# A change to a kernel

A Trainium2 kernel in raw Bass. Each change is traced through the code before it is run; then its result is given, and at the end why.

## The inputs

From the reference program:

~~~python
kernel_name = 'mk_gnn_resnorm_d1_gnn_r8_a9337d'
_drawn_inputs = setup_inputs
def setup_inputs(seed: int=0):
    np.random.seed(seed)
    _w = jnp.asarray
    def _rec_inputs():
        import jax
        import jax.numpy as jnp
        _gk = jax.random.key(seed)
        x = -0.000202 + 1 * jax.random.normal(jax.random.fold_in(_gk, 1), (12500, 64), jnp.float32)
        _s = jax.random.randint(jax.random.fold_in(_gk, 2), (100000,), 0, 12500, jnp.int32)
        _d = jax.random.randint(jax.random.fold_in(_gk, 3), (100000,), 0, 12500, jnp.int32)
        _loop = jnp.arange(12500, dtype=jnp.int32)
        src = jnp.concatenate([_s, _d, _loop])
        dst = jnp.concatenate([_d, _s, _loop])
        _o = jnp.argsort(dst, stable=True)
        src = src[_o]
        dst = dst[_o]
        edge_attr_16 = -5.3897e-05 + 0.999841 * jax.random.normal(jax.random.fold_in(_gk, 11), (212500, 16), jnp.float32)
        return (x, src, dst, edge_attr_16)
    x, src, dst, edge_attr_16 = _rec_inputs()
    def _L0_gnn_setup():
        import jax, jax.numpy as jnp
        import numpy as np
        N, E, D, ED, H, O = (12500, 200000, 64, 16, 64, 64)
        key = jax.random.key(seed)
        ks = jax.random.split(key, 8)
        fan_in = 2 * D + ED
        s = 1.0 / np.sqrt(fan_in)
        return {'x': jax.random.normal(ks[0], (N, D), dtype=jnp.float32), 'edge_attr': jax.random.normal(ks[1], (E, ED), dtype=jnp.float32), 'edge_index': jax.random.randint(ks[2], (2, E), 0, N, dtype=jnp.int32), 'W1': jax.random.normal(ks[3], (fan_in, H), dtype=jnp.float32) * s, 'b1': jnp.zeros((H,), dtype=jnp.float32), 'W2': jax.random.normal(ks[4], (2 * H + ED, H), dtype=jnp.float32) * s, 'b2': jnp.zeros((H,), dtype=jnp.float32), 'W3': jax.random.normal(ks[5], (2 * H + ED, O), dtype=jnp.float32) * s, 'b3': jnp.zeros((O,), dtype=jnp.float32)}
    _L0_gnn_all = _L0_gnn_setup()
    _L0_gnn_in = {k: v for k, v in _L0_gnn_all.items() if k in ('W1', 'b1', 'W2', 'b2', 'W3', 'b3')}
    del _L0_gnn_all
    return {'x': x, 'src': src, 'dst': dst, 'edge_attr_16': edge_attr_16, 'L0_gnn_W1': _L0_gnn_in['W1'], 'L0_gnn_b1': _L0_gnn_in['b1'], 'L0_gnn_W2': _L0_gnn_in['W2'], 'L0_gnn_b2': _L0_gnn_in['b2'], 'L0_gnn_W3': _L0_gnn_in['W3'], 'L0_gnn_b3': _L0_gnn_in['b3']}
def setup_inputs(seed=0):
    import zlib
    import numpy as np
    out = dict(_drawn_inputs(seed))
    spreads = {'L0_gnn_b1': (0.0, 0.1), 'L0_gnn_b2': (0.0, 0.577), 'L0_gnn_b3': (0.0, 0.8)}
    factors = {}
    for name, (base, spread) in spreads.items():
        noise = np.random.default_rng([zlib.crc32(name.encode()), seed]).standard_normal(out[name].shape)
        drawn = base * np.exp(spread * noise) if base else spread * noise
        out[name] = jnp.asarray(drawn.astype(out[name].dtype))
    for name, factor in factors.items():
        out[name] = (out[name] * factor).astype(out[name].dtype)
    return out
~~~

## The kernel

This version passes the check below. Parts that the changes do not touch are left out, as marked.

~~~python
import concourse.bass as bass
from concourse import mybir
from contextlib import ExitStack
def gnn_kernel(nc, x, src, dst, edge_attr, weights, out):
    fp32 = mybir.dt.float32
    bf16 = mybir.dt.bfloat16
    fp16 = mybir.dt.float16
    fp8 = mybir.dt.float8e4
    i32 = mybir.dt.int32
    u8 = mybir.dt.uint8
    ALU = mybir.AluOpType
    ACT = mybir.ActivationFunctionType
    X = mybir.AxisListType.X
    N, D = x.shape
    E, ED = edge_attr.shape
    P = nc.NUM_PARTITIONS
    LAYERS = len(weights)
    L = 125
    TILES = N // L
    T = 4
    B = T * L
    BATCHES = TILES // T
    W = 5
    CHUNKS = B // W
    ALL_CHUNKS = N // W
    KEYS = TILES * W
    COLS = KEYS + W
    assert TILES * L == N and CHUNKS == TILES and BATCHES * T == TILES
    FAR = 125
    DENSE = B - FAR
    NEAR = 5
    GW = DENSE // NEAR
    BUILDS = DENSE // W
    PIECES = 5
    SPAN = BATCHES // PIECES
    RUN = L // SPAN
    PIECE = BUILDS // RUN
    LISTS = PIECES * PIECE
    assert PIECES * SPAN == BATCHES and RUN * SPAN == L and PIECE * RUN == BUILDS
    COLUMNS = (TILES + 1) * DENSE
    BLOCK = -(-COLUMNS // 4) * 4
    PIECE_AT = [0, 16, 24, 32, 40]
    WORDS = TILES * DENSE // 2
    PAUSES = [0, 6, 12]
    QUARTERS = [0, 24, 50, 74, TILES]
    J = 11
    FJ = 18
    ROWS = [0, 112, L]
    PER_BATCH = NEAR + 1
    GROUPS = BATCHES * PER_BATCH
    GROUP_CHUNKS = GW // W
    GROUP = P * J
    FAR_GROUP = P * FJ
    STEPS = E // P
    TABLE = -(-(STEPS + 1) // 4) * 4
    TABLE_Q = TABLE // 4
    BANK = 512
    assert TABLE_Q <= BANK and COLS <= BANK and E % P and NEAR * GROUP_CHUNKS * W == DENSE
    PARTS = 3
    EXACT = 87.0
    ROUND = 12582912.0
    EPS = 1e-5
    DMA = 16
    LOWS = 5
    KEY_RING = 6
    RING = 4
    BUILD = 5
    AROWS = 3 * ED + 1
    OWN = D + AROWS
    UNIT = 10
    UNITS = TILES // UNIT
    SUM_AFTER = [1, 3, 4, 6, 8, 9]
    MASK_AT = [BUILDS * u // UNITS + 5 for u in SUM_AFTER]
    GATHERS = [FJ * k // NEAR for k in range(NEAR + 1)]
    assert BUILDS % LOWS == 0 and len(SUM_AFTER) == PER_BATCH and MASK_AT[-1] < BUILDS
    S = D + ED + 1
    rows_d = [nc.dram_tensor(f"rows_{n}", (BATCHES, L, T, D), fp32).ap() for n in range(1, LAYERS)]
    feats = [x] + [nc.dram_tensor(f"feats_{n}", (N, D), fp32).ap() for n in range(1, LAYERS)]
    counts = nc.dram_tensor("counts", (BATCHES, L, WORDS), bf16).ap()
    parts_d = [nc.dram_tensor(f"parts_{n}", (N, PARTS * D), bf16).ap() for n in range(LAYERS)]
    attr_sums = nc.dram_tensor("attr_sums", (BATCHES, AROWS, B), fp32).ap()
    starts_d = nc.dram_tensor("starts", (L * LISTS,), fp32).ap()
    far_starts_d = nc.dram_tensor("far_starts", (BATCHES,), fp32).ap()
    slow_acc = nc.dram_tensor("slow_acc", (N, S), fp32).ap()
    ctx = ExitStack()
    with ctx:
        def sb(name, shape, dt=fp32):
            return ctx.enter_context(nc.sbuf_tensor(name, shape, dt))
        def sem(name):
            return ctx.enter_context(nc.semaphore(name))
        parts_flat = sb("parts", [P, 2 * TILES * PARTS * D], bf16)
        parts = parts_flat[:, :].rearrange("p (k t a d) -> p k t a d", k=2, t=TILES, a=PARTS)
        blocks_flat = sb("blocks", [P, 2 * BLOCK], fp8)
        blocks = blocks_flat[:, :].rearrange("p (k c) -> p k c", k=2)[:, :, 0:COLUMNS].rearrange("p k (t s) -> p k t s", s=DENSE)
        block_words = blocks_flat[:, :].bitcast(bf16).rearrange("p (k c) -> p k c", k=2)
        block_codes = blocks_flat[:, :].bitcast(u8).rearrange("p (k c) -> p k c", k=2)[:, :, TILES * DENSE:COLUMNS]
        SLOT = T * PARTS * D
# ... lines 98 to 109 left out
        attr_stage = sb("attr_stage", [P, RING, FJ * ED])
# ... lines 111 to 136 left out
        flag_rows = sb("flag_rows", [L, 6])
        bad = sb("bad", [1, 1], i32)
        assert KEY_RING * COLS >= 4 * T * D
        x_rows = is_key_flat[0:L, 0:4 * T * D].bitcast(fp32).rearrange(
            "p (k t d) -> p k t d", k=2, t=T)
        cursor = [BLOCK]
        def early(width, dt, rows=L):
            at = cursor[0]
            cursor[0] += width * 4
            assert cursor[0] <= 2 * BLOCK
            return blocks_flat[0:rows, at:at + width * 4].bitcast(dt)
        dst_w = early((LISTS + 1) * 2 * P, i32).rearrange("p (k e) -> p k e", e=2 * P)
        src_w = early(LISTS * 2 * P, i32).rearrange("p (k e) -> p k e", e=2 * P)
        reached = early(PIECE * 2 * P, i32).rearrange("p (k e) -> p k e", e=2 * P)
        first_node = early(LISTS + 1, fp32)
        coarse = early(LISTS + 1, fp32)
        rest_of = early(LISTS + 1, fp32)
        base_ints = early(LISTS + 1, i32)
        starts = early(LISTS + 1, fp32)
        run_of = early(1, fp32)
        ones_row = early(P, fp32, rows=1)
        sampled = far_rows[:, :, :, :].rearrange("p k j c -> p (k j c)")
        table = sampled[0:1, 0:2 * TABLE].bitcast(i32)
        table_f = sampled[0:1, 2 * TABLE:4 * TABLE].bitcast(fp32)
        below = sampled[0:L, 0:2 * TABLE].bitcast(fp32)
        table_rows = sampled[0:L, 2 * TABLE:4 * TABLE].bitcast(fp32)
        assert 4 * TABLE <= 2 * FJ * PARTS * D
        start_row = acc_flat[0:1, 0:GROUPS + 1]
        group_len = own_sb[0:1, 0, 0:GROUPS]
        ps = ctx.enter_context(nc.psum_tensor("ps", [P, 8, BANK], fp32))
        build = ps[:, 0:BUILD, :]
        def acc_ps(g, at=slice(0, DENSE)):
            return ps[:, 5 if g < BATCHES or g % 2 else 0, at]
        turn_ps = ps[0:D, 6, 0:B]
        z_ps = ps[0:L, 6, 0:T * D].rearrange("p (t d) -> p t d", d=D)
        attr_ps = ps[D:OWN, 7, 0:B]
        table_ps = ps[0:L, 0:4, 0:TABLE_Q]
        deg_ps = ps[0:L, 7, BANK - T:BANK]
        flag_ps = ps[0:1, 7, 0:P + 2]
        def per_node(v):
            return v.rearrange("p (t a) -> p t a", a=1).to_broadcast([L, T, D])
        consts_ready = sem("consts_ready")
        table_loaded = sem("table_loaded")
        table_ready = sem("table_ready")
        table_spread = sem("table_spread")
        table_kept = sem("table_kept")
        bases_ready = sem("bases_ready")
        dst_landed = [sem(f"dst_landed{i}") for i in range(PIECES)]
        src_landed = [sem(f"src_landed{i}") for i in range(PIECES)]
        far_window_landed = sem("far_window_landed")
        starts_ready = sem("starts_ready")
        starts_stored = sem("starts_stored")
        start_row_loaded = sem("start_row_loaded")
        group_start_ready = sem("group_start_ready")
        x_staged = sem("x_staged")
        x_hi = sem("x_hi")
        x_left = sem("x_left")
        x_mid = sem("x_mid")
        x_split = sem("x_split")
        deg_turned = sem("deg_turned")
        keys_made = sem("keys_made")
        keys_turned = sem("keys_turned")
        keys_kept = sem("keys_kept")
# ... lines 200 to 234 left out
        dve_step = sem("dve_step")
# ... lines 236 to 240 left out
        ALL = LAYERS * BATCHES
        LAST = (LAYERS - 1) * BATCHES
        def slow_buf(at, width, dt=fp32, rows=P):
            return blocks_flat[0:rows, at * 4:(at + width) * 4].bitcast(dt)
        ZERO = TILES * S
# ... lines 246 to 254 left out
        AT = ZERO + 3 * S + 2 * P + 3
# ... lines 256 to 270 left out
        TURNS = STEPS + 1
        LEFT_OVER = E - STEPS * P
# ... lines 273 to 294 left out
        def slow_turns(engine, layer, turn):
            turn(0, layer * TURNS, P)
            with engine.Fori(1, STEPS) as i:
                turn(i, i + layer * TURNS, P)
            turn(STEPS, layer * TURNS + STEPS, LEFT_OVER)
# ... lines 300 to 307 left out
                def turn(i, n, count):
                    if not isinstance(i, int) or i:
                        sp.wait_ge(slow_scattered[layer], i * DMA)
                    base = i * P
                    sp.dma_start(slow_src[0:count, :], src[bass.ds(base, count)].rearrange("(e a) -> e a", a=1)
                                 ).then_inc(slow_loaded[layer][0], DMA)
                    sp.dma_start(slow_dst[0:count, :], dst[bass.ds(base, count)].rearrange("(e a) -> e a", a=1)
                                 ).then_inc(slow_loaded[layer][1], DMA)
                    sp.dma_start(slow_rows[0:count, D:D + ED], edge_attr[bass.ds(base, count), :]
                                 ).then_inc(slow_loaded[layer][2], DMA)
# ... lines 318 to 329 left out
        def slow_pool(pool):
            for layer in range(LAYERS):
                pool.wait_ge(slow_zeroed, (layer + 1) * DMA)
                def turn(i, n, count):
# ... lines 334 to 344 left out
                    nc.gpsimd.indirect_dma_start(
                        slow_acc, bass.IndirectOffsetOnAxis(ap=slow_dst[0:count, 0:1], axis=0),
                        slow_new[0:count, :], None).then_inc(slow_scattered[layer], DMA)
                slow_turns(pool, layer, turn)
        def slow_act(act):
            with act.Fori(0, TILES) as t:
                act.wait_ge(slow_var, t + 1)
                nc.scalar.activation(std[:, 0:1], var[:, 0:1], ACT.Sqrt, bias=eps[0:L, 0:1], scale=1.0 / D
                                     ).then_inc(slow_std, 1)
        def slow_dve(dve):
# ... lines 355 to 357 left out
            for layer in range(LAYERS):
                def turn(i, n, count):
                    dve.wait_ge(slow_loaded[layer][1], (i + 1) * DMA)
                    nc.vector.tensor_copy(slow_dst_f[0:count, :], slow_dst[0:count, :])
                    nc.vector.tensor_copy(slow_wide[0:count, :], slow_dst[0:count, 0:1].to_broadcast([count, P])
                                          ).then_inc(slow_dst_ready, 1)
                    dve.wait_ge(slow_turned, n + 1)
                    nc.vector.tensor_scalar(slow_same[0:count, 0:count], slow_turn_ps[0:count, 0:count],
                                            slow_dst_f[0:count, 0:1], None, ALU.is_equal).then_inc(slow_same_ready, 1)
                    dve.wait_ge(slow_total, n + 1)
                    dve.wait_ge(slow_gathered[layer], (i + 1) * (2 * DMA))
                    nc.vector.tensor_tensor(slow_new[0:count, :], slow_total_ps[0:count, :], slow_old[0:count, :], ALU.add
                                            ).then_inc(slow_new_ready, 1)
# ... lines 371 to 373 left out
                with dve.Fori(0, TILES) as t:
                    n = t + layer * TILES
                    def ordered_step(ins, k):
                        ins.then_inc(slow_step, 1)
                        dve.wait_ge(slow_step, t * per_tile + (before + k))
# ... lines 379 to 384 left out
                    if layer < LAYERS - 1:
                        nc.vector.tensor_scalar(slow_out, slow_z, 0.0, None, ALU.max).then_inc(slow_ready, 1)
                    else:
                        ordered_step(nc.vector.tensor_tensor(slow_z, slow_z, slow_x, ALU.add), 3)
# ... lines 389 to 392 left out
                        ordered_step(nc.vector.tensor_tensor(slow_sq, slow_z, slow_z, ALU.mult), 6)
                        nc.vector.tensor_reduce(var[:, 0:1], slow_sq, axis=X, op=ALU.add).then_inc(slow_var, 1)
                        dve.wait_ge(slow_std, t + 1)
                        ordered_step(nc.vector.reciprocal(rstd[:, 0:1], std[:, 0:1]), 7)
                        nc.vector.tensor_scalar(slow_out, slow_z, rstd[:, 0:1], None, ALU.mult).then_inc(slow_ready, 1)
        def slow_pe(pe):
            for layer in range(LAYERS):
                def turn(i, n, count):
                    pe.wait_ge(slow_dst_ready, n + 1)
                    nc.tensor.matmul(slow_turn_ps[:, 0:count], slow_wide[0:count, :], ident[0:count, 0:count],
                                     start=True, stop=True).then_inc(slow_turned, 1)
                    pe.wait_ge(slow_same_ready, n + 1)
                    pe.wait_ge(slow_gathered[layer], (i + 1) * (2 * DMA))
                    nc.tensor.matmul(slow_total_ps[0:count, :], slow_same[0:count, 0:count], slow_rows[0:count, :],
                                     start=True, stop=True).then_inc(slow_total, 1)
# ... lines 408 to 418 left out
        def load_h(engine, g):
            layer, b = divmod(g, BATCHES)
            if g >= 2:
                engine.wait_ge(turned, g - 1)
            if layer:
                engine.wait_ge(nodes_stored[(g - BATCHES) % 2], ((g - BATCHES) // 2 + 1) * 2 * DMA)
            table = rows_d[layer - 1][b, :, :, :] if layer else x[b * B:(b + 1) * B, :].rearrange("(t p) d -> p t d", p=L)
            for r in range(2):
                rows = slice(ROWS[r], ROWS[r + 1])
                engine.dma_start(h_rows[rows, g % 2, :, :], table[rows, :, :]).then_inc(h_loaded[g % 2], DMA)
        def load_attr(engine, g):
            b = g % BATCHES
            engine.wait_ge(attr_stored[b % 2], (b // 2 + 1) * DMA)
            if g < BATCHES + 2:
                engine.wait_ge(attr_stored[g % 2], ((g - 2) // 2 + 1) * DMA)
            engine.wait_ge(conv_ready, g - 1)
            engine.dma_start(own_sb[D:OWN, g % 2, :], attr_sums[b, :, :]).then_inc(attr_loaded[g % 2], DMA)
        def load_x(engine, g):
            b = g - LAST
            if b >= 2:
                engine.wait_ge(nodes_ready, g - 1)
            table = x[b * B:(b + 1) * B, :].rearrange("(t p) d -> p t d", p=L)
            for r in range(2):
                rows = slice(ROWS[r], ROWS[r + 1])
                engine.dma_start(x_rows[rows, g % 2, :, :], table[rows, :, :]).then_inc(x_loaded[g % 2], DMA)
        def store_nodes(engine, g):
            layer, b = divmod(g, BATCHES)
            if layer < LAYERS - 1:
                table = rows_d[layer][b, :, :, :]
            else:
                table = out[b * B:(b + 1) * B, :].rearrange("(t p) d -> p t d", p=L)
            engine.wait_ge(nodes_ready, g + 1)
            for r in range(2):
                rows = slice(ROWS[r], ROWS[r + 1])
                engine.dma_start(table[rows, :, :], node_rows[rows, g % 2, :, :]).then_inc(nodes_stored[g % 2], DMA)
        def store_attr(engine, b):
            engine.wait_ge(attr_kept, b + 1)
            engine.dma_start(attr_sums[b, :, :], own_sb[D:OWN, b % 2, :]).then_inc(attr_stored[b % 2], DMA)
        def store_parts(engine, g):
            layer, b = divmod(g, BATCHES)
            engine.wait_ge(parts_ready, g + 1)
            table = parts_d[layer + 1][b * B:(b + 1) * B, :].rearrange("(t p) c -> p t c", p=L)
            for r in range(2):
                rows = slice(ROWS[r], ROWS[r + 1])
                engine.dma_start(table[rows, :, :],
                                 parts[rows, (layer + 1) % 2, b * T:(b + 1) * T, :, :].rearrange("p t a d -> p t (a d)")
                                 ).then_inc(parts_stored[layer + 1], DMA)
        def start_of(engine, n):
            size = GROUP if n % PER_BATCH < NEAR else FAR_GROUP
            return engine.value_load(group_start[0:1, n:n + 1], min_val=0, max_val=E - size)
        def far_group(g):
            return g * PER_BATCH + NEAR if g < BATCHES else GROUPS + g - BATCHES
        def loads_of(g):
            return (g - BATCHES) // 2 + 1
        block = ctx.enter_context(nc.Block())
        @block.sync
        def _(sp):
# ... lines 476 to 513 left out
            with nc.allow_non_contiguous_dma("starts of the chunks"):
                sp.dma_start(starts_d.rearrange("(p k) -> p k", k=LISTS), starts[:, 0:LISTS]).then_inc(starts_stored, DMA)
                sp.dma_start(far_starts_d.rearrange("(b a) -> b a", a=1), starts[0:BATCHES, LISTS:LISTS + 1]
                             ).then_inc(starts_stored, DMA)
# ... lines 518 to 538 left out
            def load_far(b):
                start = start_of(sp, b * PER_BATCH + NEAR)
                sp.dma_start(far_src[:, b, :], src[bass.ds(start, FAR_GROUP)].rearrange("(p j) -> p j", j=FJ)
                             ).then_inc(far_src_loaded[b % 2], DMA)
# ... lines 543 to 576 left out
        def _(pool):
# ... lines 578 to 589 left out
            def one_by_one(edges):
                return edges.rearrange("(e a) -> e a", a=1)
            def gather_window(edges, into, k, rows, landed):
                nc.gpsimd.indirect_dma_start(
                    into[0:rows, k, :], None, one_by_one(edges),
                    bass.IndirectOffsetOnAxis(ap=base_ints[0:rows, k:k + 1], axis=0)).then_inc(landed, DMA)
# ... lines 596 to 602 left out
            def gather_rows(g, j):
                layer = g // BATCHES
                if j == 0:
                    if layer == 0:
                        pool.wait_ge(far_src_loaded[g % 2], (g // 2 + 1) * DMA)
                    if g % BATCHES <= 1:
                        pool.wait_ge(parts_stored[layer], (2 * BATCHES if layer else 2) * DMA)
                    if g >= 2:
                        pool.wait_ge(far_summed, g - 1)
                nc.gpsimd.indirect_dma_start(
                    far_rows[:, g % 2, j, :], None, parts_d[layer],
                    bass.IndirectOffsetOnAxis(ap=far_src[:, g % BATCHES, j:j + 1], axis=0)).then_inc(far_landed[g % 2], DMA)
            rests = [0]
            def rest():
                nc.gpsimd.tensor_scalar(attr_stage[:, 3, 0:256], attr_stage[:, 1, 0:256], 1.0, None, ALU.mult
                                        ).then_inc(rested, 1)
                rests[0] += 1
                pool.wait_ge(rested, rests[0])
            def gather_batch(g):
                for j in range(FJ):
                    if j in PAUSES:
                        rest()
                    gather_rows(g, j)
# ... lines 626 to 644 left out
                        for j in range(GATHERS[k], GATHERS[k + 1]):
                            gather_rows(g, j)
            for g in range(BATCHES, ALL):
                if g % BATCHES == 0:
                    gather_batch(g)
                if (g + 1) % BATCHES:
                    gather_batch(g + 1)
            pool.wait_ge(bad_ready, 1)
            worse = pool.value_load(bad[0:1, 0:1], min_val=0, max_val=1)
            with pool.If(worse > 0):
                slow_pool(pool)
        @block.scalar
        def _(act):
            act.wait_ge(table_spread, 1)
            nc.scalar.copy(table_rows.rearrange("p (q c) -> p q c", q=4), table_ps).then_inc(table_kept, 1)
            def x_part(part):
                return parts[0:L, 0, :, part, :].rearrange("p (b t) d -> p b t d", t=T)
            def keep_keys(i):
                for which, into in enumerate((keys, lows)):
                    act.wait_ge(keys_turned, 2 * i + which + 1)
                    nc.scalar.copy(into[:, i * SPAN:(i + 1) * SPAN, :].rearrange("p b (l r) -> p l b r", r=RUN),
                                   ps[:, 6 + which, 0:PIECE * L].rearrange("p (l b r) -> p l b r", l=PIECE, b=SPAN)
                                   ).then_inc(keys_kept, 1)
            keep_keys(0)
            act.wait_ge(x_staged, T * DMA)
            nc.scalar.copy(x_part(0), x_stage).then_inc(x_hi, 1)
            def keep_counts(b, n):
                c = b * BUILDS + n
                if n == 0 and b == 1:
                    act.wait_ge(starts_stored, 2 * DMA)
                if n == 0 and b >= 2:
                    act.wait_ge(counts_stored[b % 2], b // 2 * 2 * DMA)
                    act.wait_ge(applied, b - 1)
                    act.wait_ge(often_seen, b - 1)
                act.wait_ge(built, c + 1)
                nc.scalar.activation(blocks[0:L, b % 2, :, n * W:(n + 1) * W],
                                     build[0:L, c % BUILD, 0:COLS].rearrange("p (t w) -> p t w", w=W), ACT.Copy,
                                     saturate=True).then_inc(kept, 1)
            def store_counts(b):
                act.wait_ge(kept, (b + 1) * BUILDS)
                for r in range(2):
                    rows = slice(ROWS[r], ROWS[r + 1])
                    act.dma_start(counts[b, rows, :], block_words[rows, b % 2, 0:WORDS]
                                 ).then_inc(counts_stored[b % 2], DMA)
            def scale_rows(b):
                act.wait_ge(h_loaded[b % 2], (b // 2 + 1) * 2 * DMA)
                act.wait_ge(deg_kept, b + 1)
                for t in range(T):
                    n = b * T + t
                    last = nc.scalar.mul(h_rows[:, b % 2, t, :], h_rows[:, b % 2, t, :], deg[:, n:n + 1])
                last.then_inc(rows_scaled, 1)
            def make_rows(g):
                act.wait_ge(conv_taken, g + 1)
                if g >= 2:
                    act.wait_ge(nodes_stored[g % 2], g // 2 * 2 * DMA)
                for t in range(T):
                    n = g % BATCHES * T + t
                    last = nc.scalar.activation(node_rows[:, g % 2, t, :], z[:, t, :], ACT.Relu, scale=deg[:, n:n + 1])
                last.then_inc(nodes_ready, 1)
            for g in range(-1, BATCHES):
                for n in range(BUILDS):
# ... lines 706 to 726 left out
            for g in range(BATCHES, ALL):
# ... lines 728 to 735 left out
                if g >= LAST:
                    act.wait_ge(var_ready, g - LAST + 1)
                    nc.scalar.activation(std[:, :], var[:, :], ACT.Sqrt, bias=eps[0:L, 0:1],
                                         scale=1.0 / D).then_inc(std_ready, 1)
                if g < LAST:
                    make_rows(g)
# ... lines 742 to 750 left out
        def _(dve):
            steps = [0]
            def ordered(ins):
                ins.then_inc(dve_step, 1)
                steps[0] += 1
                dve.wait_ge(dve_step, steps[0])
            nc.vector.memset(table_f[:, STEPS:TABLE], 1.0e9)
            nc.vector.memset(ones_row, 1.0)
            nc.vector.memset(ones[:, :], 1.0)
            nc.vector.memset(eps[:, :], EPS)
            nc.vector.memset(is_key[:, :, KEYS:COLS], 1.0)
            nc.vector.memset(start_row[:, GROUPS:GROUPS + 1], float(E))
            ordered(nc.vector.memset(attr_parts[:, :, :, AROWS - 1:AROWS], 1.0))
            dve.wait_ge(consts_ready, 6)
            ordered(nc.vector.tensor_scalar(run_of, run_of, 1.0 / RUN, -0.48, ALU.mult, ALU.add))
            ordered(nc.vector.tensor_scalar(run_of, run_of, ROUND, None, ALU.add))
            ordered(nc.vector.tensor_scalar(run_of, run_of, ROUND, None, ALU.subtract))
            ordered(nc.vector.tensor_scalar(run_of, run_of, float(B - RUN * W), None, ALU.mult))
            ordered(nc.vector.tensor_scalar(first_node[:, 0:LISTS], first_node[:, 0:LISTS], run_of, None, ALU.add))
            dve.wait_ge(table_loaded, 2 * DMA)
            nc.vector.tensor_copy(table_f[:, 0:STEPS + 1], table[:, 0:STEPS + 1]).then_inc(table_ready, 1)
            dve.wait_ge(table_kept, 1)
            def find_bases(lists, rows):
                for k in lists:
                    last = nc.vector.tensor_scalar(below[0:rows, :], table_rows[0:rows, :], first_node[0:rows, k:k + 1], 0.0,
                                                   ALU.is_lt, ALU.add, accum_out=coarse[0:rows, k:k + 1])
                    ordered(last)
                at = coarse[0:rows, lists[0]:lists[-1] + 1]
                ordered(nc.vector.tensor_scalar(at, at, float(P), float(-P), ALU.mult, ALU.add))
                ordered(nc.vector.tensor_scalar(at, at, 0.0, float(E - 2 * P), ALU.max, ALU.min))
                return nc.vector.tensor_copy(base_ints[0:rows, lists[0]:lists[-1] + 1], at)
            def piece_bases(i):
                find_bases(range(i * PIECE, (i + 1) * PIECE), L).then_inc(bases_ready, 1)
            def firsts(rows, lists, width):
                return first_node[0:rows, lists].rearrange("p (k a) -> p k a", a=1).to_broadcast([rows, lists.stop - lists.start, width])
            def find_starts(rows, lists):
                mask = reached[0:rows, 0:lists.stop - lists.start, :]
                ordered(nc.vector.tensor_tensor(mask, dst_w[0:rows, lists, :], firsts(rows, lists, 2 * P), ALU.is_ge))
                ordered(nc.vector.tensor_reduce(rest_of[0:rows, lists], mask, axis=X, op=ALU.add))
            def sort_out(i):
                lists = slice(i * PIECE, (i + 1) * PIECE)
                dve.wait_ge(dst_landed[i], PIECE * DMA)
                find_starts(L, lists)
                dve.wait_ge(src_landed[i], PIECE * DMA)
                in_first = reached[:, :, 0:P]
                ordered(nc.vector.copy_predicated(dst_w[:, lists, P:2 * P], in_first, dst_w[:, lists, 0:P]))
                ordered(nc.vector.copy_predicated(src_w[:, lists, P:2 * P], in_first, src_w[:, lists, 0:P]))
                dst_of, src_of = dst_w[:, lists, P:2 * P], src_w[:, lists, P:2 * P]
                rel, low_of = dst_of.bitcast(fp32), src_of.bitcast(fp32)
                valid, tile_of = dst_w[:, lists, 0:P].bitcast(fp32), src_w[:, lists, 0:P].bitcast(fp32)
                nc.vector.tensor_tensor(rel, dst_of, firsts(L, lists, P), ALU.subtract)
                ordered(nc.vector.tensor_scalar(tile_of, src_of, 1.0 / L, -0.496, ALU.mult, ALU.add))
                nc.vector.tensor_scalar(valid, rel, 0.0, None, ALU.is_ge)
                ordered(nc.vector.tensor_scalar(tile_of, tile_of, ROUND, None, ALU.add))
                nc.vector.scalar_tensor_tensor(out=valid, in0=rel, scalar=float(W), in1=valid, op0=ALU.is_lt, op1=ALU.mult)
                ordered(nc.vector.tensor_scalar(tile_of, tile_of, ROUND, None, ALU.subtract))
                nc.vector.tensor_reduce(found_of[:, lists], valid, axis=X, op=ALU.add)
                nc.vector.scalar_tensor_tensor(out=rel, in0=tile_of, scalar=float(W), in1=rel, op0=ALU.mult, op1=ALU.add)
                ordered(nc.vector.scalar_tensor_tensor(out=low_of, in0=tile_of, scalar=float(-L), in1=src_of, op0=ALU.mult, op1=ALU.add))
                nc.vector.tensor_scalar(low_of, low_of, 1.0, None, ALU.add)
                nc.vector.scalar_tensor_tensor(out=rel, in0=rel, scalar=1.0, in1=valid, op0=ALU.add, op1=ALU.mult
                                               ).then_inc(keys_made, 1)
            def give_starts():
                lists = slice(LISTS, LISTS + 1)
                dve.wait_ge(far_window_landed, DMA)
                find_starts(BATCHES, lists)
                ordered(nc.vector.scalar_tensor_tensor(out=starts[:, 0:LISTS], in0=coarse[:, 0:LISTS], scalar=float(2 * P),
                                                       in1=rest_of[:, 0:LISTS], op0=ALU.add, op1=ALU.subtract))
                nc.vector.scalar_tensor_tensor(out=starts[0:BATCHES, lists], in0=coarse[0:BATCHES, lists], scalar=float(2 * P),
                                               in1=rest_of[0:BATCHES, lists], op0=ALU.add, op1=ALU.subtract
                                               ).then_inc(starts_ready, 1)
            def place_groups():
                dve.wait_ge(start_row_loaded, PER_BATCH * DMA)
                ordered(nc.vector.tensor_tensor(group_len, start_row[:, 1:GROUPS + 1], start_row[:, 0:GROUPS], ALU.subtract))
                far_len = group_len.rearrange("a (b k) -> a b k", k=PER_BATCH)[:, :, NEAR:PER_BATCH]
                far_start = start_row[:, 0:GROUPS].rearrange("a (b k) -> a b k", k=PER_BATCH)[:, :, NEAR:PER_BATCH]
                ordered(nc.vector.tensor_scalar(far_len, far_len, float(GROUP - FAR_GROUP), None, ALU.add))
                ordered(nc.vector.tensor_reduce(flags[:, 2:3], group_len, axis=X, op=ALU.max))
                ordered(nc.vector.tensor_scalar(far_start, far_start, float(E - FAR_GROUP), None, ALU.min))
                nc.vector.tensor_scalar(group_start[:, :], start_row[:, 0:GROUPS], float(E - GROUP), None, ALU.min
                                        ).then_inc(group_start_ready, 1)
                nc.vector.tensor_scalar(flags[:, 2:3], flags[:, 2:3], float(GROUP) + 0.5, None, ALU.is_ge)
            def x_part(part):
                return parts[0:L, 0, :, part, :].rearrange("p (b t) d -> p b t d", t=T)
            def set_up(n):
                if n == 0:
                    piece_bases(3)
                elif n == 1:
                    dve.wait_ge(x_hi, 1)
                    nc.vector.tensor_tensor(x_stage, x_stage, x_part(0), ALU.subtract).then_inc(x_left, 1)
                elif n == 4:
                    find_bases([LISTS], BATCHES)
                    ordered(nc.vector.engine_nop())
                    piece_bases(4)
                elif n == 10:
                    dve.wait_ge(x_mid, 1)
                    nc.vector.tensor_tensor(x_part(2), x_stage, x_part(1), ALU.subtract).then_inc(x_split, 1)
                elif n in PIECE_AT:
                    sort_out(PIECE_AT.index(n))
                elif n == PIECE_AT[-1] + 1:
                    give_starts()
                elif n == 60:
                    place_groups()
            for i in range(3):
                piece_bases(i)
            sort_out(0)
            def make_low(b, n):
                m = (b * BUILDS + n) // LOWS
                if n == 0 and b % SPAN == 0:
                    dve.wait_ge(keys_kept, 2 * (b // SPAN + 1))
                if m >= 2:
                    dve.wait_ge(built, (m - 1) * LOWS)
                nc.vector.tensor_tensor(
                    is_low[:, m % 2, :, :],
                    from_one[:, 0:L].rearrange("p (a l) -> p a l", a=1).to_broadcast([P, LOWS, L]),
                    lows[:, b, n:n + LOWS].rearrange("p (c a) -> p c a", a=1).to_broadcast([P, LOWS, L]),
                    ALU.is_equal)
            def make_key(b, n):
                c = b * BUILDS + n
                if c >= KEY_RING:
                    dve.wait_ge(built, c - KEY_RING + 1)
                nc.vector.tensor_scalar(is_key[:, c % KEY_RING, 0:KEYS], from_one[:, :], keys[:, b, n:n + 1],
                                        None, ALU.is_equal).then_inc(keyed, 1)
            def make_mask(b, k):
                n = b * PER_BATCH + k
                if n >= 2:
                    dve.wait_ge(attr_summed, n - 1)
                dve.wait_ge(attr_landed[n % RING], (n // RING + 1) * 2 * DMA)
                nc.vector.scalar_tensor_tensor(
                    out=masks[:, n % 2, :, :],
                    in0=dst_stage[:, n % RING, :].rearrange("p (j a) -> p j a", a=1).to_broadcast([P, J, GW]),
                    scalar=float(b * B + k * GW - 1),
                    in1=from_one[:, 0:GW].rearrange("p (a n) -> p a n", a=1).to_broadcast([P, J, GW]),
                    op0=ALU.subtract, op1=ALU.is_equal).then_inc(masked, 1)
# ... lines 885 to 897 left out
            def keep_acc(g):
                dve.wait_ge(far_summed, g + 1)
                if g:
                    dve.wait_ge(conv_ready, g)
                nc.vector.tensor_copy(acc_sb, acc_ps(g, slice(0, B))).then_inc(acc_kept, 1)
            def keep_attr(b):
                dve.wait_ge(attr_summed, (b + 1) * PER_BATCH)
                if b >= 2:
                    dve.wait_ge(attr_stored[b % 2], b // 2 * DMA)
                nc.vector.tensor_copy(own_sb[D:OWN, b % 2, :], attr_ps).then_inc(attr_kept, 1)
            def keep_deg(b):
                dve.wait_ge(deg_turned, b + 1)
                nc.vector.tensor_copy(deg[:, b * T:(b + 1) * T], deg_ps).then_inc(deg_kept, 1)
            def keep_h(g):
                dve.wait_ge(turned, g + 1)
                nc.vector.tensor_copy(own_sb[0:D, g % 2, :], turn_ps).then_inc(h_kept, 1)
            def look(b):
                dve.wait_ge(kept, (b + 1) * BUILDS)
                nc.vector.tensor_reduce(often[:, b:b + 1], block_codes[0:L, b % 2, :], axis=X, op=ALU.max
                                        ).then_inc(often_seen, 1)
            def make_nodes(g):
                layer, b = divmod(g, BATCHES)
                dve.wait_ge(conv_ready, g + 1)
                if g:
                    dve.wait_ge(*((parts_ready, g) if g <= LAST else (nodes_ready, g)))
                if 1 <= g <= LAST:
                    dve.wait_ge(nodes_ready, g)
# ... lines 925 to 940 left out
                ordered(nc.vector.tensor_tensor(left[:, :, :], z[:, :, :], z[:, :, :], ALU.mult))
                nc.vector.tensor_reduce(var[:, :], left[:, :, :], axis=X, op=ALU.add).then_inc(var_ready, 1)
                dve.wait_ge(std_ready, n + 1)
                ordered(nc.vector.reciprocal(rstd[:, :], std[:, :]))
# ... lines 945 to 1003 left out
        def _(pe):
            pe.wait_ge(consts_ready, 6)
            pe.wait_ge(table_ready, 1)
            for q in range(4):
                last = nc.tensor.matmul(table_ps[:, q, :], ones_row[:, 0:L], table_f[:, q * TABLE_Q:(q + 1) * TABLE_Q],
                                        start=True, stop=True)
            last.then_inc(table_spread, 1)
            def turn_keys(i):
                pe.wait_ge(keys_made, i + 1)
                if i:
                    pe.wait_ge(keys_kept, 2 * i)
                lists = slice(i * PIECE, (i + 1) * PIECE)
                for which, of in enumerate((dst_w, src_w)):
                    made = of[:, lists, P:2 * P].bitcast(fp32)
                    for l in range(PIECE):
                        last = nc.tensor.transpose(ps[:, 6 + which, l * L:(l + 1) * L], made[:, l, :], ident[0:L, 0:L])
                    last.then_inc(keys_turned, 1)
            turn_keys(0)
            pe.wait_ge(w_loaded, (4 + PARTS) * LAYERS * DMA)
            def build_chunk(b, n):
                c = b * BUILDS + n
                pe.wait_ge(keyed, c + 1)
                if c >= BUILD:
                    pe.wait_ge(kept, c - BUILD + 1)
                else:
                    pe.wait_ge(table_kept, 1)
                nc.tensor.matmul(build[0:L, c % BUILD, 0:COLS], is_low[:, c // LOWS % 2, c % LOWS, :],
                                 is_key[:, c % KEY_RING, 0:COLS], start=True, stop=True).then_inc(built, 1)
            def apply_wide(g, t):
                layer, b = divmod(g, BATCHES)
                if t == 0:
                    if layer == 0:
                        pe.wait_ge(kept, (b + 1) * BUILDS)
                        if b == 0:
                            pe.wait_ge(x_split, 1)
                            pe.wait_ge(keys_kept, 2 * PIECES)
                    elif b == 0:
                        pe.wait_ge(parts_ready, g - 1)
                    if g >= 1:
                        pe.wait_ge(acc_kept, g if g <= BATCHES else g - 1)
                if layer and b == 0 and t == TILES - T:
                    pe.wait_ge(parts_ready, g)
# ... lines 1046 to 1049 left out
            def apply_narrow(g, tiles):
                layer = g // BATCHES
                for t in tiles:
                    side = t % 2 * D
                    last = nc.tensor.matmul(acc_ps(g)[side:side + D, :], parts[0:L, layer % 2, t, 2, :],
                                            blocks[0:L, g % 2, t, :], start=False, stop=(t >= TILES - 2))
                return last
            def sum_attr(b, k):
# ... lines 1058 to 1066 left out
                for j in range(js):
                    last = nc.tensor.matmul(attr_ps[:, at], attr_parts[:, group % 2, j, 0:AROWS], mask[:, j, :],
                                            start=(j == 0), stop=(j == js - 1))
                last.then_inc(attr_summed, 1)
            def sum_far(g):
                at = slice(DENSE, B)
                pe.wait_ge(masked, far_group(g) + 1)
                pe.wait_ge(far_landed[g % 2], (g // 2 + 1) * FJ * DMA)
                for j in range(FJ):
                    nc.tensor.matmul(acc_ps(g, at), far_rows[:, g % 2, j, 0:2 * D], far_masks[:, g % 2, j, :],
                                     start=(j == 0), stop=False)
                for j in range(FJ):
                    side = j % 2 * D
                    last = nc.tensor.matmul(acc_ps(g, at)[side:side + D, :], far_rows[:, g % 2, j, 2 * D:3 * D],
                                            far_masks[:, g % 2, j, :], start=False, stop=(j >= FJ - 2))
                last.then_inc(far_summed, 1)
            def turn_deg(b):
                pe.wait_ge(attr_kept, b + 1)
                if b:
                    pe.wait_ge(deg_kept, b)
                for t in range(T):
                    last = nc.tensor.matmul(deg_ps[:, t:t + 1], own_sb[D:OWN, b % 2, t * L:(t + 1) * L],
                                            ident[D:OWN, OWN - 1:OWN], start=True, stop=True)
                last.then_inc(deg_turned, 1)
            def turn_h(g):
                pe.wait_ge(h_loaded[g % 2], (g // 2 + 1) * 2 * DMA)
                if g < BATCHES:
                    pe.wait_ge(rows_scaled, g + 1)
                if g:
                    pe.wait_ge(conv_taken, g)
                for t in range(T):
                    last = nc.tensor.transpose(turn_ps[:, t * L:(t + 1) * L], h_rows[:, g % 2, t, :], ident[0:L, 0:L])
                last.then_inc(turned, 1)
            def conv(g, tiles):
                layer, b = divmod(g, BATCHES)
# ... lines 1102 to 1113 left out
                if tiles[-1] == T - 1:
                    last.then_inc(conv_ready, 1)
            for g in range(-1, BATCHES):
                for u in range(UNITS):
# ... lines 1118 to 1132 left out
                    if g >= 0:
                        last = apply_narrow(g, unit)
                        if u == UNITS - 1:
                            last.then_inc(applied, 1)
                        if u in SUM_AFTER:
                            sum_attr(g, SUM_AFTER.index(u))
# ... lines 1139 to 1147 left out
            for g in range(BATCHES, ALL):
                for q in range(4):
# ... lines 1150 to 1156 left out
                    last = apply_narrow(g, tiles)
                    last.then_inc(block_used[q], 1)
                    if g % BATCHES == 0:
                        if q == 0:
# ... lines 1161 to 1178 left out
                if g == BATCHES:
                    pe.wait_ge(flags_ready, 1)
                    nc.tensor.transpose(flag_ps[:, 0:L], flag_rows[:, 0:1], ident[0:L, 0:L])
                    for n in range(2):
                        last = nc.tensor.matmul(flag_ps[:, L + n:L + n + 1], flag_rows[:, 1 + n:2 + n], ones[0:L, :],
                                                start=True, stop=True)
                    last.then_inc(flags_turned, 1)
            turn_h(ALL - 1)
            conv(ALL - 1, range(T))
# ... lines 1188 to 1191 left out
_INS = ["x", "src", "dst", "edge_attr_16", "L0_gnn_W1", "L0_gnn_b1", "L0_gnn_W2", "L0_gnn_b2",
        "L0_gnn_W3", "L0_gnn_b3"]
def kernel(**inputs):
# ... lines 1195 to 1200 left out
    for name in _INS:
        a = _np.ascontiguousarray(inputs[name])
        arrays[f"in_{name}"] = a
        aps[name] = nc.dram_tensor(f"in_{name}", a.shape, _mybir.dt.from_np(a.dtype), kind="ExternalInput").ap()
    out = nc.dram_tensor("out_0", inputs["x"].shape, _mybir.dt.float32, kind="ExternalOutput").ap()
# ... lines 1206 to 1210 left out
~~~

## The check

Each version is built for the chip and then run in the instruction-level simulator with its race detector on. The run must end, and the outputs must be finite and agree with the reference within bounds. A version can fail by a data race, a semaphore race, a deadlock, NaN or inf, wrong values, a read of memory that it has not written, or a refusal by the build. The simulator fills memory that was never written with NaN and refuses most reads of bytes that still belong to an earlier tile.

## Change 1, to the kernel above

~~~diff
--- before.py
+++ after.py
@@ -36,6 +36,7 @@
     RUN = L // SPAN
     PIECE = BUILDS // RUN
     LISTS = PIECES * PIECE
+    ACT_LISTS = 2 * PIECE
     assert PIECES * SPAN == BATCHES and RUN * SPAN == L and PIECE * RUN == BUILDS
     COLUMNS = (TILES + 1) * DENSE
     BLOCK = -(-COLUMNS // 4) * 4
@@ -149,6 +150,7 @@
         src_w = early(LISTS * 2 * P, i32).rearrange("p (k e) -> p k e", e=2 * P)
         reached = early(PIECE * 2 * P, i32).rearrange("p (k e) -> p k e", e=2 * P)
         first_node = early(LISTS + 1, fp32)
+        half_before = early(LISTS + 1, fp32)
         coarse = early(LISTS + 1, fp32)
         rest_of = early(LISTS + 1, fp32)
         base_ints = early(LISTS + 1, i32)
@@ -161,6 +163,7 @@
         below = sampled[0:L, 0:2 * TABLE].bitcast(fp32)
         table_rows = sampled[0:L, 2 * TABLE:4 * TABLE].bitcast(fp32)
         assert 4 * TABLE <= 2 * FJ * PARTS * D
+        signs = attr_stage[:, :, :].rearrange("p s c -> p (s c)")[0:L, 0:TABLE // 2].bitcast(bf16)
         start_row = acc_flat[0:1, 0:GROUPS + 1]
         group_len = own_sb[0:1, 0, 0:GROUPS]
         ps = ctx.enter_context(nc.psum_tensor("ps", [P, 8, BANK], fp32))
@@ -181,6 +184,8 @@
         table_spread = sem("table_spread")
         table_kept = sem("table_kept")
         bases_ready = sem("bases_ready")
+        halves_ready = sem("halves_ready")
+        signed = sem("signed")
         dst_landed = [sem(f"dst_landed{i}") for i in range(PIECES)]
         src_landed = [sem(f"src_landed{i}") for i in range(PIECES)]
         far_window_landed = sem("far_window_landed")
@@ -657,6 +662,14 @@
         def _(act):
             act.wait_ge(table_spread, 1)
             nc.scalar.copy(table_rows.rearrange("p (q c) -> p q c", q=4), table_ps).then_inc(table_kept, 1)
+            act.wait_ge(table_kept, 1)
+            act.wait_ge(halves_ready, 2)
+            for k in range(ACT_LISTS, LISTS + 1):
+                rows = L if k < LISTS else BATCHES
+                if k > ACT_LISTS:
+                    act.wait_ge(signed, k - ACT_LISTS)
+                nc.scalar.activation(signs[0:rows, :], table_rows[0:rows, :], ACT.Sign, bias=half_before[0:rows, k:k + 1],
+                                     scale=-1.0, accum_out=coarse[0:rows, k:k + 1]).then_inc(signed, 1)
             def x_part(part):
                 return parts[0:L, 0, :, part, :].rearrange("p (b t) d -> p b t d", t=T)
             def keep_keys(i):
@@ -767,16 +780,23 @@
             ordered(nc.vector.tensor_scalar(run_of, run_of, ROUND, None, ALU.subtract))
             ordered(nc.vector.tensor_scalar(run_of, run_of, float(B - RUN * W), None, ALU.mult))
             ordered(nc.vector.tensor_scalar(first_node[:, 0:LISTS], first_node[:, 0:LISTS], run_of, None, ALU.add))
+            nc.vector.tensor_scalar(half_before[:, 0:LISTS], first_node[:, 0:LISTS], -0.5, None, ALU.add).then_inc(halves_ready, 1)
+            nc.vector.tensor_scalar(half_before[0:BATCHES, LISTS:LISTS + 1], first_node[0:BATCHES, LISTS:LISTS + 1], -0.5, None,
+                                    ALU.add).then_inc(halves_ready, 1)
             dve.wait_ge(table_loaded, 2 * DMA)
             nc.vector.tensor_copy(table_f[:, 0:STEPS + 1], table[:, 0:STEPS + 1]).then_inc(table_ready, 1)
             dve.wait_ge(table_kept, 1)
             def find_bases(lists, rows):
-                for k in lists:
-                    last = nc.vector.tensor_scalar(below[0:rows, :], table_rows[0:rows, :], first_node[0:rows, k:k + 1], 0.0,
-                                                   ALU.is_lt, ALU.add, accum_out=coarse[0:rows, k:k + 1])
-                    ordered(last)
                 at = coarse[0:rows, lists[0]:lists[-1] + 1]
-                ordered(nc.vector.tensor_scalar(at, at, float(P), float(-P), ALU.mult, ALU.add))
+                if lists[0] < ACT_LISTS:
+                    for k in lists:
+                        last = nc.vector.tensor_scalar(below[0:rows, :], table_rows[0:rows, :], first_node[0:rows, k:k + 1], 0.0,
+                                                       ALU.is_lt, ALU.add, accum_out=coarse[0:rows, k:k + 1])
+                        ordered(last)
+                    ordered(nc.vector.tensor_scalar(at, at, float(P), float(-P), ALU.mult, ALU.add))
+                else:
+                    dve.wait_ge(signed, lists[-1] + 1 - ACT_LISTS)
+                    ordered(nc.vector.tensor_scalar(at, at, float(P) / 2, float(TABLE * P // 2 - P), ALU.mult, ALU.add))
                 ordered(nc.vector.tensor_scalar(at, at, 0.0, float(E - 2 * P), ALU.max, ALU.min))
                 return nc.vector.tensor_copy(base_ints[0:rows, lists[0]:lists[-1] + 1], at)
             def piece_bases(i):
@@ -833,15 +853,9 @@
             def x_part(part):
                 return parts[0:L, 0, :, part, :].rearrange("p (b t) d -> p b t d", t=T)
             def set_up(n):
-                if n == 0:
-                    piece_bases(3)
-                elif n == 1:
+                if n == 1:
                     dve.wait_ge(x_hi, 1)
                     nc.vector.tensor_tensor(x_stage, x_stage, x_part(0), ALU.subtract).then_inc(x_left, 1)
-                elif n == 4:
-                    find_bases([LISTS], BATCHES)
-                    ordered(nc.vector.engine_nop())
-                    piece_bases(4)
                 elif n == 10:
                     dve.wait_ge(x_mid, 1)
                     nc.vector.tensor_tensor(x_part(2), x_stage, x_part(1), ALU.subtract).then_inc(x_split, 1)
@@ -851,9 +865,12 @@
                     give_starts()
                 elif n == 60:
                     place_groups()
-            for i in range(3):
+            for i in range(PIECES - 1):
                 piece_bases(i)
             sort_out(0)
+            find_bases([LISTS], BATCHES)
+            ordered(nc.vector.engine_nop())
+            piece_bases(PIECES - 1)
             def make_low(b, n):
                 m = (b * BUILDS + n) // LOWS
                 if n == 0 and b % SPAN == 0:
~~~

### Trace

1. The diff, hunk by hunk.
 - `ACT_LISTS = 2 * PIECE` is a new constant.
 - `half_before` is a new `early` column block in the upper half of `blocks_flat`.
 - `signs` is a bf16 view over `attr_stage`.
 - `halves_ready` and `signed` are new semaphores.
 - ScalarE gets a loop of Sign activations that write `signs` and columns of `coarse`.
 - VectorE gets two writes of `half_before`, and `find_bases` splits into a counting branch and a branch that waits on `signed`.
 - `set_up` loses its branches n == 0 and n == 4; their work moves before the main loop, around `sort_out(0)`.

2. Numbers. L = 125, TILES = 100, B = 500, BATCHES = 25, W = 5, DENSE = 375, BUILDS = 75, RUN = 25, PIECE = 3, LISTS = 15, ACT_LISTS = 6. E = 212500, STEPS = 1660, TABLE = 1664. Lists 0..5 stay on VectorE. Lists 6..14 and the far list 15 go to ScalarE, ten activations in all.

3. Space of the `early` region. COLUMNS = 101·375 = 37875 and BLOCK = 37876 bytes. `dst_w` takes 16·256·4 = 16384, `src_w` 15360 and `reached` 3072, which makes 34816. Six 16-column blocks at 64 bytes add 384 (35200), `run_of` adds 4, and `ones_row` adds 512: 35716 of 37876. The assert in `early` holds and every start stays a multiple of 4.

4. Shape of `signs`. `attr_stage` holds 4·288 = 1152 fp32 per partition. `[0:L, 0:TABLE // 2]` takes 832 of them, and the bf16 view has 1664 columns, equal to the width of `table_rows` (2·TABLE bf16 viewed as fp32 = 1664). `signs` covers slots 0 and 1 and the first 256 words of slot 2; slot 3 begins at 864. All operands are in SBUF, `bias` is a [rows, 1] fp32 pointer, `scale` is an immediate and `accum_out` is an fp32 [rows, 1]. The Trainium skill's ScalarE pages state `func(scale * in + bias)` with an accumulator that sums the fp32 results along the free dim, for bf16 or fp32 operands. The operands are legal.

5. Is the arithmetic equal? Sign of `half_before - table` is +1 where table ≤ first − 1 and −1 where table ≥ first. Node numbers are integers, so the argument is never 0. With c entries below, the sum is c − (1664 − c) = 2c − 1664. The old result is 128c − 128. The new one is 64·(2c − 1664) + 1664·128//2 − 128 = 128c − 106496 + 106496 − 128. These are equal, and every value is an exact fp32 integer. The padding of 1.0e9 in columns 1661..1663 gives −1 each, and TABLE counts those columns. For c = 0 both forms give −128, clamped to 0 by the unchanged line. The values agree.

6. Who writes `half_before` before the first read? The two VectorE `tensor_scalar` lines follow the `ordered(...)` addition to `first_node[:, 0:LISTS]`. Column 15 of `first_node` is not touched by that addition, and it comes from before `dve.wait_ge(consts_ready, 6)`, as the old `find_bases([LISTS], BATCHES)` also needed. Column 15 is filled on rows 0:25 only, and the activation for k = 15 uses `rows = BATCHES`. ScalarE waits `halves_ready` ≥ 2, the full count from one engine. It also waits its own `table_kept` before reading `table_rows`. Both reads are ordered.

7. ScalarE's loop by hand. k = 6 needs no `signed`. k = 7 waits 1, k = 10 waits 4 and k = 15 waits 9. So each overwrite of `signs` comes after the previous activation completed, and the accumulators go one at a time. After the loop `signed` reaches 10.

8. VectorE's waits. Piece 2 has lists 6..8 and waits 3. Piece 3 has 9..11 and waits 6. The far list waits 15 + 1 − 6 = 10. Piece 4 has 12..14 and waits 9, already met. Each wait covers exactly the columns that `at` spans. While VectorE rewrites columns 6..8 of `coarse`, ScalarE may write columns 9..15, which are other bytes. Pieces 0 and 1 begin at lists 0 and 3, both below 6, so they count in `below` and never touch `signs`.

9. Can the new order deadlock? `halves_ready` is raised before VectorE waits `table_loaded`. ScalarE's sign loop waits only on `table_spread`, `table_kept`, `halves_ready` and `signed`. Those need PE's table matmuls, which need `table_ready` from VectorE before any `signed` wait. `sort_out(0)` waits `dst_landed[0]`, fed after the bases of piece 0. ScalarE reaches `keep_keys(0)` after its ten activations, with nothing in them depending on `keys_turned`. No cycle is formed.

10. Removed branches. `set_up(0)` held piece 3, and `set_up(4)` held the far list, the nop and piece 4. The order of `bases_ready` increments is still 0, 1, 2, 3, 4, with the far copy and `engine_nop` ordered before the fifth. Pool's waits on `bases_ready` are left out, but both the count and what each value promises are unchanged. The `x_hi` wait stays at n == 1.

11. Does anything else use the bytes of `signs` too early? Group loads into `attr_stage` use the placed starts: `start_of` reads `group_start`, which `place_groups` writes at n == 60, after VectorE passed `signed` ≥ 10. `load_group` itself is left out; that dependency of the address comes from the printed lines. `rest()` reads slot 1 on Pool. Printed calls to it sit in `gather_batch`, used for g ≥ 25 in the printed loop, while the layer 0 piece shown calls `gather_rows` directly. Lines 626 to 644 are partly left out, as are Pool's first lines, where an initial memset of `attr_stage` could stand. A first window gather of piece 4 would in any case follow `bases_ready` = 5, hence `signed` = 10. No printed line collides.

12. Later reuse of `table_rows`, `half_before` and `coarse`. `far_rows` is gathered only after `far_src_loaded`, whose starts come from `place_groups`, so ScalarE's reads of `table_rows` are over. `keep_counts(1, 0)` writes the upper half of `blocks_flat` after `starts_stored` ≥ 32, which follows `give_starts`, which follows `signed` ≥ 10. Both reuses are ordered by a chain of completions. The PSUM use of `table_ps` still ends at `table_kept`.

13. Function table. Sign is listed by the Trainium skill among the cheap functions with a budget of 1 ULP, and loads are placed before each activation that needs one. A result of exactly ±1 makes the sum exact.

14. Weighing. No fault was found in the printed lines. The riskiest new access is the write of `signs` over `attr_stage`, because some users of that buffer are left out. For the loads it closes on `dve.wait_ge(signed, lists[-1] + 1 - ACT_LISTS)` with value 10, ahead of `place_groups`. The remaining risk is an unseen early use of `attr_stage`. The forecast is a pass.

Verdict before the run: it passes the check (chance of passing: 83 in 100).

### Result

The version failed with a data race.

~~~text
RaceCondition: Single-core race (core 0)
WRITE(blocks) without proper synchronization with prior op READ(blocks) which is PE instruction #5, but this WRITE is only synchronized with PE instructions through #4.
Prior Instruction I-22893 :  PE Matmult wait:S[keys_made]>=1 out=[dt.float32@ps_set+3072:[[4096, 128], [1, 125]]] in=[dt.float32@ident_set:[[128, 125], [1, 125]], dt.float32@blocks_set+9597:[[18938, 125], [1, 128]]] start_tensor_calc=True stop_tensor_calc=True is_transpose=True tile_size=(128, 128) tile_position=(0, 0) 
Current Instruction I-16082 : DVE CopyPredicated wait:S[src_landed0]>=48 out=[dt.int32@blocks_set+9597:[[18938, 125], [256, 3], [1, 128]]] in=[dt.int32@blocks_set+17405:[[18938, 125], [256, 3], [1, 128]], dt.int32@blocks_set+9469:[[18938, 125], [256, 3], [1, 128]]]  update:S[dve_step]++1
~~~

## Trying a fix

The write is DVE's `copy_predicated` on `dst_w[:, 0:3, P:2 * P]`: 37876 bytes are 9469 fp32 words, and P more gives 9597. Its wait `S[src_landed0]>=48` is PIECE * DMA, so this is `sort_out(0)`. The prior read is PE's fifth instruction, the first transpose of `turn_keys(0)`, released by `keys_made` 1; the write is synchronized only through the four table matmuls. A first `sort_out(0)` precedes that release, so this is a second one. `PIECE_AT[0]` is 0, and the removed branch `if n == 0:` shadowed it; `set_up(0)` now falls into `elif n in PIECE_AT:`. A repair must leave a single call of `sort_out(0)`, here by keeping n == 0 out of that branch: another wait would still sort finished keys and raise `keys_made` once too often. `PIECE_AT[1:]` keeps `index(n)` right. No branch matches the removed n == 4.

~~~diff
--- before.py
+++ after.py
@@ -860,5 +860,5 @@
                     dve.wait_ge(x_mid, 1)
                     nc.vector.tensor_tensor(x_part(2), x_stage, x_part(1), ALU.subtract).then_inc(x_split, 1)
-                elif n in PIECE_AT:
+                elif n in PIECE_AT[1:]:
                     sort_out(PIECE_AT.index(n))
                 elif n == PIECE_AT[-1] + 1:
~~~

With 0 outside the tested list, `sort_out` runs once per piece: piece 0 before the loop and pieces 1 to 4 at 16, 24, 32 and 40. `keys_made` ends at 5, and `set_up(0)` does nothing. No count or space changes. The run stopped early, so a fault in left-out users of `attr_stage` may still be hidden under `signs`. The `signed` waits, sums and later reuses hold on recount, so a pass is likely. Chance of passing: 88 in 100.

The patched version passed the check.

The pass confirms that the second `sort_out(0)` was the fault and that no other fault shows in this check; the patched version was not run on a chip. The patch cures it by removing the repeated call, adds no wait, and gives up no part of the change: piece 0 is still sorted before the loop. An explicit n == 0 branch that does nothing, placed ahead of the membership test, would also serve. The try's "No count or space changes" holds for space only: the patch takes the raises of `keys_made` from six to five. The call of `set_up` stands in left-out lines; the message and the pass bear out that it runs with 0, because the patch changes only which branch 0 takes.

## Why change 1 failed

The rule that decides the case is the code's own: an if/elif chain takes the first branch whose condition holds. Until the change, the n == 0 branch stood first and kept that value from the membership test.

A chip would be harmed too. The Trainium skill says engines run in parallel and are ordered only by semaphores. Even with lucky timing, the second pass reads the first pass's float bits as integer node numbers, rewrites `rest_of` and lets `turn_keys(1)` through before piece 1 is sorted (not run).

The trace in hindsight. Step 10 went wrong. It says the removed branches held piece 3, the far list, the nop and piece 4, and checks only that the `bases_ready` increments keep their order and promise, and that the `x_hi` wait stays. It never evaluated the remaining chain for n == 0 and n == 4.

The printed list `PIECE_AT = [0, 16, 24, 32, 40]` was enough to catch it. For n = 4 no branch matches; for n = 0 one does.

Step 9 treated `sort_out(0)` as a single call, so `keys_made` was never counted: six raises against the five that `turn_keys` expects. Step 14's "No fault was found in the printed lines" falls with this, and so does its claim that the remaining risk is an unseen early use of `attr_stage`. The arithmetic of step 5 and the byte count of step 3 (35716 of 37876) recount correctly; the patched version keeps both unchanged.

To carry over. When a change deletes a branch from an if/elif chain, evaluate the remaining conditions for the deleted branch's values: here membership in `PIECE_AT` caught n == 0 and repeated an in-place step whose one-time waits were already met.
